# A change to a kernel

A Trainium2 kernel in Tile for eight cores. Each change is traced through the code before it is run; then its result is given, and at the end why.

## The inputs

From the reference program:

~~~python
kernel_name = 'mk_adj_preln_d2_adj_r2_659172'
_drawn_inputs = setup_float32
def setup_float32(seed: int=0):
    np.random.seed(seed)
    _w = jnp.asarray
    def _rec_inputs():
        import jax
        import jax.numpy as jnp
        _gk = jax.random.key(0)
        x = -0.0005207 + 1.001 * jax.random.normal(jax.random.fold_in(_gk, 1), (8192, 128), jnp.float32)
        _a = jax.random.bernoulli(jax.random.fold_in(_gk, 2), 0.00195312, (8192, 8192))
        _a = jnp.logical_or(_a, jnp.swapaxes(_a, -1, -2))
        _a = jnp.logical_or(_a, jnp.eye(8192, dtype=bool))
        _af = _a.astype(jnp.float32)
        adj = _af
        return (x, adj)
    x, adj = _rec_inputs()
    def _L0_gnn_setup():
        import jax, jax.numpy as jnp
        import numpy as np
        N = 4096
        D = 128
        ALPHA = 0.2
        NEG_INF = -9000000000000000.0
        key = jax.random.key(0)
        k1, k2, k3, k4, k5, k6 = jax.random.split(key, 6)
        inputs = jax.random.normal(k1, (N, D), dtype=jnp.float32)
        adj = (jax.random.uniform(k2, (N, N)) < 32.0 / N).astype(jnp.float32)
        adj = jnp.maximum(adj, jnp.eye(N, dtype=jnp.float32))
        cmt_weight = jax.random.uniform(k3, (N, 1), dtype=jnp.float32)
        W = jax.random.normal(k4, (D, D), dtype=jnp.float32) * (1.0 / np.sqrt(D))
        a1 = jax.random.normal(k5, (D, 1), dtype=jnp.float32) * 0.1
        a2 = jax.random.normal(k6, (D, 1), dtype=jnp.float32) * 0.1
        return {'inputs': inputs, 'adj': adj, 'cmt_weight': cmt_weight, 'W': W, 'a1': a1, 'a2': a2}
    _L0_gnn_all = _L0_gnn_setup()
    _L0_gnn_in = {k: v for k, v in _L0_gnn_all.items() if k in ('cmt_weight', 'W', 'a1', 'a2')}
    del _L0_gnn_all
    def _L1_gnn_setup():
        import jax, jax.numpy as jnp
        import numpy as np
        N = 10000
        D = 128
        F = 128
        K = F // 8
        key = jax.random.key(0)
        k1, k2, k3, k4, k5 = jax.random.split(key, 5)
        h = jax.random.normal(k1, (N, D), dtype=jnp.float32)
        adj = jax.random.uniform(k2, (N, N), dtype=jnp.float32)
        W1 = jax.random.normal(k3, (D, K), dtype=jnp.float32) * 0.05
        W2 = jax.random.normal(k4, (K, D, F), dtype=jnp.float32) * 0.05
        b = jax.random.normal(k5, (K, F), dtype=jnp.float32) * 0.05
        return {'h': h, 'adj': adj, 'W1': W1, 'W2': W2, 'b': b}
    _L1_gnn_all = _L1_gnn_setup()
    _L1_gnn_in = {k: v for k, v in _L1_gnn_all.items() if k in ('W1', 'W2', 'b')}
    del _L1_gnn_all
    return {'x': x, 'adj': adj, 'L0_gnn_cmt_weight': _L0_gnn_in['cmt_weight'], 'L0_gnn_W': _L0_gnn_in['W'], 'L0_gnn_a1': _L0_gnn_in['a1'], 'L0_gnn_a2': _L0_gnn_in['a2'], 'L1_gnn_W1': _L1_gnn_in['W1'], 'L1_gnn_W2': _L1_gnn_in['W2'], 'L1_gnn_b': _L1_gnn_in['b']}
def setup_float32(seed=0):
    import zlib
    import numpy as np
    out = dict(_drawn_inputs(seed))
    spreads = {}
    factors = {'L0_gnn_a1': 6.427, 'L1_gnn_b': 6.357}
    for name, (base, spread) in spreads.items():
        noise = np.random.default_rng([zlib.crc32(name.encode()), seed]).standard_normal(out[name].shape)
        drawn = base * np.exp(spread * noise) if base else spread * noise
        out[name] = jnp.asarray(drawn.astype(out[name].dtype))
    for name, factor in factors.items():
        out[name] = (out[name] * factor).astype(out[name].dtype)
    return out
def setup_inputs():
    return {k: jnp.asarray(v).astype(jnp.bfloat16) for k, v in setup_float32(0).items()}
~~~

## The kernel

This version passes the check below.

~~~python
from contextlib import ExitStack
from concourse import mybir
from concourse.masks import make_identity
BF = mybir.dt.bfloat16
F32 = mybir.dt.float32
A = mybir.AluOpType
AF = mybir.ActivationFunctionType
GROUPS = [list(range(8))]
R = 1024
D = 128
K = 16
NA = 6
NB = 2
WA = NA * 128
WB = NB * 128
EPS = 1e-5
TINY = 1e-32
SHIFT = 24.0
BIG = 2.0 ** 126
def input_shard_spec():
    rows = ("core_a", "core_b", "hbm")
    return {"x": (rows, None), "adj": (rows, None)}
def kernel(tc, ins, outs):
    nc = tc.nc
    x, adj, out = ins["x"], ins["adj"], outs[0]
    W, a1, a2 = ins["L0_gnn_W"], ins["L0_gnn_a1"], ins["L0_gnn_a2"]
    W1, W2, b = ins["L1_gnn_W1"], ins["L1_gnn_W2"], ins["L1_gnn_b"]
    unitsA = [(r, (th * 4 + j, th * 4 + j + 1), 0, WA) for th in range(2) for r in range(8) for j in (0, 2)]
    unitsB = [(r, tuple(range(4 * th, 4 * th + 4)), WA, WB) for th in range(2) for r in range(8)]
    units = unitsA + unitsB
    NUA, NU = len(unitsA), len(units)
    with ExitStack() as st:
        st.enter_context(tc.manual_schedule())
        cp = st.enter_context(tc.sbuf_pool(name="const", bufs=1))
        wp = st.enter_context(tc.sbuf_pool(name="work", bufs=2))
        natp = st.enter_context(tc.sbuf_pool(name="nat", bufs=1))
        adjp = st.enter_context(tc.sbuf_pool(name="adjt", bufs=1))
        ep = st.enter_context(tc.sbuf_pool(name="ew", bufs=1))
        tp_ = st.enter_context(tc.psum_pool(name="tps", bufs=1))
        accp = st.enter_context(tc.psum_pool(name="accps", bufs=1))
        NNAT = 9
        NQ = 64
        qorder = [q for q in range(NQ) if q < 32 or q % 4 != 3] + [q for q in range(32, NQ) if q % 4 == 3]
        qpos = {q: i for i, q in enumerate(qorder)}
        nat = {}
        def load(q):
            th, r, Tq = q // 32, (q // 4) % 8, q % 4
            t = natp.tile([128, 2, 512], BF, name=f"nat{q}", offset=(qpos[q] % NNAT) * 2048)
            j0 = r * R + th * 512
            nc.sync.dma_start(out=t[:], in_=adj[Tq * 256:(Tq + 1) * 256, j0:j0 + 512].rearrange("(p s) j -> p s j", s=2))
            nat[q] = t
        xs = cp.tile([128, 8, D], BF, name="xs", tag="xs")
        xr = x[:, :].rearrange("(T p s) d -> p T s d", p=128, s=2)
        Wext = cp.tile([128, 128], BF, name="Wext")
        for g in range(2):
            if g == 1:
                nc.sync.dma_start(out=Wext[:], in_=W[:, :])
            nc.sync.dma_start(out=xs[:, 4 * g:4 * g + 4, :].rearrange("p (T s) d -> p T s d", s=2), in_=xr[:, 2 * g:2 * g + 2])
        a12 = cp.tile([128, 2], BF, name="a12")
        nc.scalar.dma_start(out=a12[:, 1:2], in_=a2[:, :])
        nc.scalar.dma_start(out=a12[:, 0:1], in_=a1[:, :])
        nc.scalar.preload_act_table_set("natural_log_exp_and_others")
        for q in qorder[:NNAT]:
            load(q)
        ident = cp.tile([128, 128], BF, name="ident")
        make_identity(nc, ident[:])
        W1s = cp.tile([128, K], BF, name="W1s")
        W2s = cp.tile([128, K, 128], BF, name="W2s")
        bs = cp.tile([K, 128], BF, name="bs")
        def late_loads():
            nc.sync.dma_start(out=W1s[:], in_=W1[:, :])
            nc.sync.dma_start(out=W2s[:], in_=W2[:, :, :].rearrange("k c f -> c k f"))
            nc.sync.dma_start(out=bs[:], in_=b[:, :])
        eps_t = cp.tile([128, 1], F32, name="eps_t")
        nc.vector.memset(eps_t[:], EPS)
        sh_t = cp.tile([128, 1], F32, name="sh_t")
        nc.vector.memset(sh_t[:], -SHIFT)
        tiny = cp.tile([128, 128], BF, name="tiny")
        nc.vector.memset(tiny[:], TINY)
        mine = cp.tile([128, 9, 130], BF, name="mine", tag="m1")
        nc.vector.memset(mine[:, 8, 128:130], 8.0)
        Wp = cp.tile([128, 8, 9, 130], BF, name="Wp", tag="gather")
        c1 = tc.collective(replica_groups=GROUPS, shared_outs=[Wp[:]], sems=2)
        cc1 = c1.__enter__()
        adjT = {}
        msk = {}
        Pt = {}
        pT = {}
        rings = [0]
        def ring():
            rings[0] += 1
            return (rings[0] - 1) % 4
        def T_pe(q, tag):
            th, r, Tq = q // 32, (q // 4) % 8, q % 4
            if Tq == 0:
                adjT[r, th] = adjp.tile([128, 4, R], BF, name=f"aT{q}")
            ps = tp_.tile([128, 4, 256], BF, name="pT", tag=tag)
            for j in range(4):
                for i in range(2):
                    c = (j // 2) * 256 + j % 2
                    nc.tensor.transpose(ps[:, j, i * 128:(i + 1) * 128], nat[q][:, i, c:c + 255:2], ident[:])
            pT[q] = ps
        def T_evac(q, evac=nc.scalar.copy):
            th, r, Tq = q // 32, (q // 4) % 8, q % 4
            evac(adjT[r, th][:, :, Tq * 256:(Tq + 1) * 256], pT[q][:])
        def T(q, evac=nc.scalar.copy):
            T_pe(q, f"t{ring()}")
            T_evac(q, evac)
            if qpos[q] + NNAT < NQ:
                load(qorder[qpos[q] + NNAT])
        def aT(r, jt, lo, hi):
            return adjT[r, jt // 4][:, jt % 4, lo:hi]
        def unit_view(t, u):
            r, jts, lo, w = units[u]
            return t[:, 0:len(jts) * w].rearrange("p (a b) -> p a b", b=w)
        def mask_src(u):
            r, jts, lo, w = units[u]
            return adjT[r, jts[0] // 4][:, jts[0] % 4:jts[0] % 4 + len(jts), lo:lo + w]
        POFF, MOFF, USZ = 0, 4 * 3072, 3072
        def u_ts(u, n, slot):
            r, jts, lo, w = units[u]
            if n == 0:
                Pt[u] = ep.tile([128, 1536], BF, name=f"P{u}", offset=POFF + slot * USZ)
            nc.vector.tensor_scalar(Pt[u][:, n * w:(n + 1) * w], Rb[:, lo:lo + w], Wp[:, r, jts[n], 129:130], None, op0=A.max)
        def u_mask(u, act, slot):
            msk[u] = ep.tile([128, 1536], BF, name=f"msk{u}", offset=MOFF + slot * USZ)
            if act:
                nc.scalar.activation(unit_view(msk[u], u), mask_src(u), AF.Relu, scale=BIG)
            else:
                nc.vector.tensor_scalar(unit_view(msk[u], u), mask_src(u), 0.0, None, op0=A.is_gt)
        def u_tt(u, act, pool):
            r, jts, lo, w = units[u]
            nw = len(jts) * w
            (nc.gpsimd if pool else nc.vector).tensor_tensor(Pt[u][:, 0:nw], Pt[u][:, 0:nw], msk[u][:, 0:nw], op=A.min if act else A.mult)
        accA = [accp.tile([128, 3, 129], F32, name=f"acc0_{g}", tag=f"a{g}") for g in range(2)]
        accB = accp.tile([128, 2, 129], F32, name="acc0_2", tag="b")
        def acc0(ib):
            return accA[ib // 3][:, ib % 3, :] if ib < NA else accB[:, ib - NA, :]
        started = set()
        def MM(u):
            r, jts, lo, w = units[u]
            for n, jt in enumerate(jts):
                for i in range(w // 128):
                    ib = lo // 128 + i
                    bank = ib // 3
                    nc.tensor.matmul(acc0(ib), Pt[u][:, n * w + i * 128:n * w + (i + 1) * 128], Wp[:, r, jt, 0:129],
                                     start=bank not in started, stop=False, skip_group_check=True)
                    started.add(bank)
        hno = iter((0, 1))
        def ln_stats(src, nt):
            stats = wp.tile([128, nt, 6], F32, name="stats", tag="st")
            mv = wp.tile([128, nt, 2], F32, name="mv", tag="mv")
            rstd = wp.tile([128, nt], F32, name="rstd", tag="rs")
            for t in range(nt):
                nc.vector.bn_stats(stats[:, t, :], src(t))
            for t in range(nt):
                nc.vector.bn_aggr(mv[:, t, :], stats[:, t, :])
            return mv, rstd
        def ln_rstd(mv, rstd):
            nc.scalar.activation(rstd[:], mv[:, :, 1], AF.Ln, bias=eps_t[:, 0:1])
            nc.scalar.activation(rstd[:], rstd[:], AF.Exp, scale=-0.5)
        def ln_norm(src, nt, mv, rstd):
            if nt == 4:
                hn = ep.tile([128, nt, D], BF, name="hn", offset=MOFF + USZ + next(hno) * 1024)
            else:
                hn = wp.tile([128, nt, D], BF, name="hn", tag="hn")
            for t in range(nt):
                nc.vector.tensor_scalar(hn[:, t, :], src(t), mv[:, t, 0:1], rstd[:, t:t + 1], op0=A.subtract, op1=A.mult)
            return hn
        def ln_T(hn, nt, dst):
            ps = tp_.tile([128, nt * 128], BF, name="ph", tag=f"t{ring()}")
            for t in range(nt):
                nc.tensor.transpose(ps[:, t * 128:(t + 1) * 128], hn[:, t, :], ident[:])
            nc.scalar.activation(dst, ps[:], AF.Relu)
        hT = ep.tile([128, R], BF, name="hT", offset=MOFF + 2 * USZ)
        vq = cp.tile([128, 8], F32, name="vq")
        def proj(g):
            ps = tp_.tile([128, 4, 128], F32, name="pwh", tag=f"t{ring()}")
            pf = tp_.tile([128, 4], F32, name="pf", tag=f"t{ring()}")
            for t in range(4):
                nc.tensor.matmul(pf[:, t:t + 1], hT[:, (4 * g + t) * 128:(4 * g + t + 1) * 128], w2c[:], start=(t == 0), stop=(t == 3), skip_group_check=True)
            for t in range(4):
                nc.tensor.matmul(ps[:, t, :], hT[:, (4 * g + t) * 128:(4 * g + t + 1) * 128], Wext[:], start=(t == 0), stop=(t == 3), skip_group_check=True)
            nc.scalar.activation(vq[:, 4 * g:4 * g + 4], pf[:], AF.Exp, scale=0.2)
            nc.scalar.activation(mine[:, 4 * g:4 * g + 4, 129:130].rearrange("p a b -> p (a b)"), pf[:], AF.Exp, scale=0.8, bias=sh_t[:, 0:1])
            nc.vector.tensor_tensor(mine[:, 4 * g:4 * g + 4, 0:128], ps[:], vq[:, 4 * g:4 * g + 4].unsqueeze(2).to_broadcast([128, 4, 128]), op=A.mult)
            nc.vector.tensor_copy(mine[:, 4 * g:4 * g + 4, 128:129].rearrange("p a b -> p (a b)"), vq[:, 4 * g:4 * g + 4])
        def bcast(cc, sem, dst, src):
            return cc.remote_dma_broadcast_einops(dst, src, remote_sem=sem, repeat="R p t f -> S p R t f")
        s0 = lambda t: xs[:, t, :]
        s1 = lambda t: xs[:, 4 + t, :]
        mv0, rs0 = ln_stats(s0, 4)
        ln_rstd(mv0, rs0)
        mv1, rs1 = ln_stats(s1, 4)
        ln_rstd(mv1, rs1)
        psw = tp_.tile([128, 128], BF, name="psw", tag=f"t{ring()}")
        nc.tensor.transpose(psw[:], Wext[:], ident[:])
        WT = cp.tile([128, 128], BF, name="WT")
        nc.vector.tensor_copy(WT[:], psw[:])
        T(0)
        hn0 = ln_norm(s0, 4, mv0, rs0)
        psa = tp_.tile([128, 2], F32, name="psa", tag=f"t{ring()}")
        nc.tensor.matmul(psa[:], WT[:], a12[:], start=True, stop=True)
        ln_T(hn0, 4, hT[:, 0:512])
        w2c = cp.tile([128, 1], BF, name="w2c")
        nc.vector.tensor_copy(w2c[:], psa[:, 1:2])
        hn1 = ln_norm(s1, 4, mv1, rs1)
        w1bc = cp.tile([128, 128], BF, name="w1bc")
        nc.vector.tensor_copy(w1bc[:], psa[:, 0:1].to_broadcast([128, 128]))
        proj(0)
        inc0 = bcast(cc1, cc1.sems[0], Wp[:, :, 0:4, :], mine[:, 0:4, :])
        ln_T(hn1, 4, hT[:, 512:1024])
        T(1, nc.vector.tensor_copy)
        proj(1)
        T(2)
        pse = tp_.tile([128, 128], F32, name="pse", tag=f"t{ring()}")
        for t in range(8):
            nc.tensor.matmul(pse[:], hT[:, t * 128:(t + 1) * 128], Wext[:], start=(t == 0), stop=(t == 7))
        nc.vector.tensor_copy(mine[:, 8, 0:128], pse[:])
        inc1 = bcast(cc1, cc1.sems[1], Wp[:, :, 4:9, :], mine[:, 4:9, :])
        Rb = cp.tile([128, R], BF, name="Rb")
        for g in range(2):
            ps = tp_.tile([128, 512], F32, name="pr", tag=f"t{ring()}")
            nc.tensor.matmul(ps[:], w1bc[:], hT[:, g * 512:(g + 1) * 512], start=True, stop=True)
            nc.scalar.activation(Rb[:, g * 512:(g + 1) * 512], ps[:], AF.Exp, scale=-0.8, bias=sh_t[:, 0:1])
            nc.vector.tensor_scalar(Rb[:, g * 512:(g + 1) * 512], Rb[:, g * 512:(g + 1) * 512], 1.0, None, op0=A.min)
        cc1.wait_inc(cc1.sems[0], inc0, acquire=[Wp[:, :, 0:4, :]])
        cc1.wait_inc(cc1.sems[1], inc1, acquire=[Wp[:, :, 4:9, :]])
        esum = cp.tile([128, 129], BF, name="esum")
        x1 = None
        nodeT, h2T, px, Gs, sends, rec, lnst, hns, tmp, mxs = {}, {}, {}, {}, {}, {}, {}, {}, {}, {}
        KK = K // 2
        state = {}
        acc1 = []
        ops = []
        class Op:
            def __init__(self, eng, dur, prio, fn, deps=(), acq=None, reads=(), lat=None):
                self.eng, self.dur, self.prio, self.fn, self.acq, self.reads = eng, dur, prio, fn, acq, reads
                self.deps = [d for d in deps if d is not None]
                self.lat = {"PE": 0.25, "ACT": 0.17, "DVE": 0.14, "POOL": 0.16, "NET": 0.0, "SP": 2.1}[eng] if lat is None else lat
                self.start = self.end = self.slot = None
                self.left = 0
                for o in reads:
                    o.left += 1
                ops.append(self)
        def schedule(free_at, slots):
            free = dict(free_at)
            pool = {c: [(0.0, i) for i in range(n)] for c, n in slots.items()}
            todo = list(ops)
            order = []
            while todo:
                best = {}
                for o in todo:
                    if any(d.end is None for d in o.deps) or (o.acq and not pool[o.acq]):
                        continue
                    t = max([free[o.eng]] + [d.end + (d.lat if d.eng != o.eng else 0.0) for d in o.deps])
                    if o.acq:
                        t = max(t, min(pool[o.acq])[0])
                    k = best.get(o.eng)
                    if k is None:
                        best[o.eng] = [t, [(t, o)]]
                    else:
                        k[0] = min(k[0], t)
                        k[1].append((t, o))
                eng, (t0, cand) = min(best.items(), key=lambda e: e[1][0])
                t, o = min((c for c in cand if c[0] <= t0 + 0.02), key=lambda c: -c[1].prio)
                o.start, o.end = t, t + o.dur
                if o.acq:
                    e = min(pool[o.acq])
                    pool[o.acq].remove(e)
                    o.slot = e[1]
                free[eng] = o.end
                for w in o.reads:
                    w.left -= 1
                    w.last = max(getattr(w, "last", 0.0), o.end + o.lat)
                    if w.left == 0:
                        pool[w.acq].append((w.last, w.slot))
                order.append(o)
                todo.remove(o)
            return sorted(order, key=lambda o: o.start)
        evac_op = {}
        loads = {}
        for i, q in enumerate(qorder):
            if i < 3:
                evac_op[q] = None
                continue
            if i >= NNAT + 3:
                loads[q] = Op("SP", 0.79, 900 - i, lambda q=q: load(q), deps=[loads["pe", qorder[i - NNAT]]])
            t = Op("PE", 0.57, 600 - i, None, deps=[loads.get(q)], acq="t")
            loads["pe", q] = t
            t.fn = lambda q=q, t=t: T_pe(q, f"t{t.slot}")
            evac_op[q] = Op("ACT", 0.93, 600 - i, lambda q=q: T_evac(q), deps=[t], reads=[t])
        lateW = Op("SP", 3.0, 0, late_loads, deps=[loads[qorder[-1]]])
        Wdep = {}
        for th, t in ((0, 14.5), (1, 18.5)):
            Wdep[th] = Op("NET", 0.0, 0, lambda: None)
            Wdep[th].end = t
            ops.remove(Wdep[th])
        mmA, mmB, uop = [], [], {}
        for u, (r, jts, lo, w) in enumerate(units):
            isA = u < NUA
            n = u if isA else u - NUA
            th = jts[0] // 4
            g4 = 4 * (th * 8 + r)
            src = [evac_op[g4 + i] for i in ((0, 1, 2) if isA else (3,))]
            pool = (n % 2 == 1 and n < NUA - 3) if isA else (n % 2 == 1 and n < 14)
            act = not pool and (not isA or n >= 28)
            if pool and isA:
                lastpool = u
            pr = 900 - n if isA else 500 - n
            gate = [] if isA else [mmA[-4]]
            t1 = Op("DVE", 0.36 if isA else 0.22, pr, None, deps=[Wdep[th]] + gate, acq="P")
            t1.fn = lambda u=u, t=t1: u_ts(u, 0, t.slot)
            ts = [t1] + [Op("DVE", 0.36 if isA else 0.22, pr, lambda u=u, i=i: u_ts(u, i, None), deps=[t1]) for i in range(1, len(jts))]
            nw = len(jts) * w
            m = Op("ACT" if act else "DVE", 0.1 + nw * 0.00083 if act else 0.09 + nw * 0.00026, pr, None, deps=src + [t1], acq="m")
            m.fn = lambda u=u, m=m, a=act: u_mask(u, a, m.slot)
            t = uop[u] = Op("POOL" if pool else "DVE", nw * 0.00203 if pool else 0.1 + nw * 0.00053, pr, lambda u=u, a=act, p=pool: u_tt(u, a, p), deps=ts + [m], reads=[m])
            mm = Op("PE", 0.07 * nw / 128, pr, lambda u=u: MM(u), deps=[t], reads=[t1])
            (mmA if isA else mmB).append(mm)
        def f_esum():
            ps = tp_.tile([128, 129], F32, name="pes", tag=f"t{es.slot}")
            for r in range(8):
                nc.tensor.matmul(ps[:], ident[:], Wp[:, r, 8, 0:129], start=(r == 0), stop=(r == 7))
            state["pes"] = ps
        es = Op("PE", 0.57, 610, f_esum, deps=[mmA[20]], acq="t")
        es2 = Op("ACT", 0.25, 1000, lambda: nc.scalar.copy(esum[:], state["pes"][:]), deps=[es], reads=[es])
        def f_cx():
            c1.__exit__(None, None, None)
            state["Xp"] = [natp.tile([128, 8, 2, 128], BF, name=f"Xp{g}", offset=4096 * g) for g in range(4)]
            state["cx"] = tc.collective(replica_groups=GROUPS, shared_outs=[t[:] for t in state["Xp"]], sems=4)
            state["cc"] = state["cx"].__enter__()
        cxop = Op("POOL", 0.5, 2000, f_cx, deps=[loads["pe", qorder[-1]], uop[lastpool]])
        xalloc = []
        def f_tiny(ts):
            def f():
                for ib in ts:
                    nc.tensor.matmul(acc0(ib), tiny[:], esum[:], start=False, stop=True, skip_group_check=True)
                if not xalloc:
                    xalloc.append(cp.tile([128, 8, D], F32, name="x1", tag="m1"))
            return f
        def warm(n, prio, deps, tag):
            def f():
                wt = accp.tile([128, 512], F32, name="warm", tag=tag)
                for _ in range(n):
                    nc.tensor.matmul(wt[:], ident[:], Rb[:, 0:512], start=True, stop=True)
            return Op("PE", 0.28 * n, prio, f, deps=deps)
        tinyA = Op("PE", 0.42, 1000, f_tiny(range(6)), deps=mmA + [es2])
        tinyB = Op("PE", 0.14, 1000, f_tiny(range(6, 8)), deps=mmB + [es2])
        arrive, l1ops, node_op = {}, [], {}
        relu_op = {}
        pxe = {}
        def xv(g):
            return xalloc[0][:, 2 * g:2 * g + 2, :]
        def build_chain(g):
            pr = 1000 + 10 * (3 - g)
            ts = (2 * g, 2 * g + 1)
            tiny_op = tinyA if g < 3 else tinyB
            def f_recip():
                rec[g] = wp.tile([128, 2], F32, name="rec", tag="rec")
                for n, ib in enumerate(ts):
                    nc.vector.reciprocal(rec[g][:, n:n + 1], acc0(ib)[:, 128:129])
            def f_relu():
                for n, ib in enumerate(ts):
                    nc.scalar.activation(xalloc[0][:, ib, :], acc0(ib)[:, 0:128], AF.Relu, scale=rec[g][:, n:n + 1])
            def f_add():
                nc.vector.tensor_tensor(xv(g), xv(g), xs[:, 2 * g:2 * g + 2, :], op=A.add)
            def f_stats():
                lnst[g] = ln_stats(lambda t: xalloc[0][:, 2 * g + t, :], 2)
            def f_norm():
                hns[g] = ln_norm(lambda t: xalloc[0][:, 2 * g + t, :], 2, *lnst[g])
            def f_T():
                tmp[g] = tp_.tile([128, 256], BF, name="ph", tag=f"t{oT.slot}")
                for t in range(2):
                    nc.tensor.transpose(tmp[g][:, t * 128:(t + 1) * 128], hns[g][:, t, :], ident[:])
            def f_h2():
                h2T[g] = cp.tile([128, 256], BF, name=f"h2T{g}")
                nc.scalar.activation(h2T[g][:], tmp[g][:], AF.Relu)
            def f_node():
                state["pn", g] = tp_.tile([K, 256], F32, name="pn", tag=f"t{on.slot}")
                nc.tensor.matmul(state["pn", g][:], W1s[:], h2T[g][:], start=True, stop=True)
            def f_nodecp():
                nT = cp.tile([K, 256], BF, name=f"nodeT{g}")
                nc.scalar.copy(nT[:], state["pn", g][:])
                nodeT[ts[0]], nodeT[ts[1]] = nT[:, 0:128], nT[:, 128:256]
            o1 = Op("DVE", 0.16, pr, f_recip, deps=[tiny_op])
            relu_op[g] = Op("ACT", 0.52, pr, f_relu, deps=[o1])
            o2 = Op("DVE", 0.36, pr, f_add, deps=[relu_op[g]])
            o3 = Op("DVE", 0.72, pr, f_stats, deps=[o2])
            o4 = Op("ACT", 0.45, pr, lambda: ln_rstd(*lnst[g]), deps=[o3])
            o5 = Op("DVE", 0.54, pr, f_norm, deps=[o4])
            oT = Op("PE", 0.2, pr, f_T, deps=[o5], acq="t")
            oh = Op("ACT", 0.28, pr, f_h2, deps=[oT], reads=[oT])
            on = Op("PE", 0.14, pr - 5, f_node, deps=[oh, lateW], acq="t")
            oc = Op("ACT", 0.28, pr - 50, f_nodecp, deps=[on], reads=[on])
            node_op[g] = oc
            if g < 3:
                pxo = Op("PE", 0.0, pr, lambda: None, deps=[oh, cxop] + ([pxe[0]] if g == 2 else []), acq="t" if g == 1 else None, lat=0.0)
            else:
                pxo = Op("PE", 0.0, pr, lambda: None, deps=[oh, relu_op[3]], lat=0.0)
            def px_tile():
                if g == 1:
                    return tp_.tile([128, 2, 128], F32, name="px1", tag=f"t{pxo.slot}")
                return accp.tile([128, 2, 128], F32, name=f"px{g}", tag="b" if g == 3 else "d")
            bcs, cps, gms = [], [], []
            for k2 in range(KK):
                def f_bc(k2=k2):
                    pb = tp_.tile([128, 2, 256], F32, name="pb", tag=f"t{bcs[k2].slot}")
                    for i in range(2):
                        k = 2 * k2 + i
                        nc.tensor.matmul(pb[:, i, :], W1s[:, k:k + 1].to_broadcast([128, 128]), h2T[g][:], start=(i == 0), stop=(i == 1), skip_group_check=True)
                    state["pb", g, k2] = pb
                def f_cp(k2=k2):
                    sl = cps[k2].slot
                    if sl == 0:
                        G = natp.tile([128, 2, 256], BF, name=f"G{g}{k2}", offset=17408)
                    else:
                        G = wp.tile([128, 2, 256], BF, name=f"G{g}{k2}", tag=f"G{sl}", bufs=1)
                    nc.scalar.copy(G[:], state["pb", g, k2][:])
                    Gs[g, k2] = G
                def f_mul(k2=k2):
                    nc.vector.tensor_tensor(Gs[g, k2][:], Gs[g, k2][:], h2T[g][:].unsqueeze(1).to_broadcast([128, 2, 256]), op=A.mult)
                def f_gm(k2=k2):
                    if k2 == 0:
                        px[g] = px_tile()
                    for i in range(2):
                        k = 2 * k2 + i
                        for t in range(2):
                            nc.tensor.matmul(px[g][:, t, :], Gs[g, k2][:, i, t * 128:(t + 1) * 128], W2s[:, k, :],
                                             start=(k == 0 and t == 0), stop=(k == K - 1), skip_group_check=True)
                b_ = Op("PE", 0.28, pr - 1, f_bc, deps=[oh, lateW, cxop], acq="t")
                c_ = Op("ACT", 0.5, pr - 1, f_cp, deps=[b_, cxop], acq="G", reads=[b_])
                m_ = Op("DVE", 0.35, pr - 1, f_mul, deps=[c_])
                g_ = Op("PE", 0.29, pr, f_gm, deps=[m_, pxo] + gms[-1:], reads=[c_])
                bcs.append(b_)
                cps.append(c_)
                gms.append(g_)
            def f_mx():
                mxs[g] = natp.tile([128, 2, 128], BF, name=f"mx{g}", offset=16384 + g % 2 * 512)
                nc.scalar.copy(mxs[g][:], px[g][:])
            pxe[g] = Op("ACT", 0.28, pr, f_mx, deps=gms, reads=[pxo] if g == 1 else [])
            def f_send():
                sends[g] = bcast(state["cc"], state["cc"].sems[g], state["Xp"][g][:], mxs[g][:])
            sd = Op("POOL", 0.1, 1500, f_send, deps=[pxe[g], cxop])
            arrive[g] = Op("NET", 5.5, 0, lambda: state["cc"].wait_inc(state["cc"].sems[g], sends[g], acquire=[state["Xp"][g][:]]), deps=[sd])
        def l1(g, ib, r):
            if not acc1:
                acc1.extend(accp.tile([128, 4, 128], F32, name=f"acc1_{i}", tag=f"a{i}") for i in range(2))
            for i in range(2):
                bank = ("L1", ib // 4)
                nc.tensor.matmul(acc1[ib // 4][:, ib % 4, :], aT(r, 2 * g + i, ib * 128, (ib + 1) * 128), state["Xp"][g][:, r, i, :],
                                 start=bank not in started, stop=False, skip_group_check=True)
                started.add(bank)
        warm(6, 990, [tinyA], "d")
        for g in range(4):
            build_chain(g)
        for g in range(3):
            for ib in range(8):
                for hf in range(2):
                    def f(g=g, ib=ib, hf=hf):
                        for r in range(4 * hf, 4 * hf + 4):
                            l1(g, ib, r)
                    Op("PE", 0.57, 100 - 10 * g - ib, f, deps=[arrive[g], relu_op[2]])
        for o in schedule({"PE": 12.0, "ACT": 12.5, "DVE": 13.2, "POOL": 12.0, "NET": 0.0, "SP": 18.0}, {"t": 4, "P": 4, "m": 3, "G": 3}):
            o.fn()
        x1 = xalloc[0]; print("SIM", "T63", loads["pe", 63].start, "mm", [round(m.start,1) for m in mmA[::4]], "tinyA", tinyA.start, "arr", [arrive[g].start for g in range(4)], "tinyB", tinyB.start, "end", max(o.end for o in ops))
        state["cx"].__exit__(None, None, None)
        og = cp.tile([128, 8, 8, D], BF, name="og", tag="gather")
        c2 = tc.collective(replica_groups=GROUPS, shared_outs=[og[:]], sems=4)
        cc2 = c2.__enter__()
        mo = cp.tile([128, 8, D], BF, name="mo", tag="xs")
        for pc in range(4):
            for ib in (2 * pc, 2 * pc + 1):
                nc.tensor.matmul(acc1[ib // 4][:, ib % 4, :], nodeT[ib], bs[:], start=False, stop=False, skip_group_check=True)
                for r in range(8):
                    l1(3, ib, r)
            lo = (2 * pc) % 4
            nc.vector.scalar_tensor_tensor(mo[:, 2 * pc:2 * pc + 2, :], acc1[pc // 2][:, lo:lo + 2, :], 0.0, x1[:, 2 * pc:2 * pc + 2, :], op0=A.max, op1=A.add)
            inc = bcast(cc2, cc2.sems[pc], og[:, :, 2 * pc:2 * pc + 2, :], mo[:, 2 * pc:2 * pc + 2, :])
            cc2.wait_inc(cc2.sems[pc], inc, acquire=[og[:, :, 2 * pc:2 * pc + 2, :]])
        c2.__exit__(None, None, None)
        for pc in range(4):
            o = out[:, :].rearrange("(r T p s) d -> T p r (s d)", r=8, p=128, s=2)[pc]
            for g, eng in enumerate((nc.sync, nc.scalar)):
                eng.dma_start(out=o[:, 4 * g:4 * g + 4, :], in_=og[:, 4 * g:4 * g + 4, 2 * pc:2 * pc + 2, :].rearrange("p r s d -> p r (s d)"))
~~~

## The check

Each version is built for the chip and then run in the instruction-level simulator with its race detector on. The run must end, and the outputs must be finite and agree with the reference within bounds. A version can fail by a data race, a semaphore race, a deadlock, NaN or inf, wrong values, a read of memory that it has not written, or a refusal by the build. The simulator fills memory that was never written with NaN and refuses most reads of bytes that still belong to an earlier tile. Tile gives a tile its slot at its first write; tiles of one tag take their slots in the order in which the code first writes them, while other ready work may be reordered; a deadlock over slots is found when the kernel is built.

## Change 1, to the kernel above

~~~diff
--- before.py
+++ after.py
@@ -1,5 +1,5 @@
 from contextlib import ExitStack
-from concourse import mybir
+from concourse import bass, mybir
 from concourse.masks import make_identity
 BF = mybir.dt.bfloat16
 F32 = mybir.dt.float32
@@ -36,6 +36,7 @@
         natp = st.enter_context(tc.sbuf_pool(name="nat", bufs=1))
         adjp = st.enter_context(tc.sbuf_pool(name="adjt", bufs=1))
         ep = st.enter_context(tc.sbuf_pool(name="ew", bufs=1))
+        drp = st.enter_context(tc.tile_pool(name="dram", bufs=1, space=bass.MemoryType.DRAM))
         tp_ = st.enter_context(tc.psum_pool(name="tps", bufs=1))
         accp = st.enter_context(tc.psum_pool(name="accps", bufs=1))
         NNAT = 9
@@ -380,7 +381,7 @@
                 state["pn", g] = tp_.tile([K, 256], F32, name="pn", tag=f"t{on.slot}")
                 nc.tensor.matmul(state["pn", g][:], W1s[:], h2T[g][:], start=True, stop=True)
             def f_nodecp():
-                nT = cp.tile([K, 256], BF, name=f"nodeT{g}")
+                nT = state["nT", g] = cp.tile([K, 256], BF, name=f"nodeT{g}")
                 nc.scalar.copy(nT[:], state["pn", g][:])
                 nodeT[ts[0]], nodeT[ts[1]] = nT[:, 0:128], nT[:, 128:256]
             o1 = Op("DVE", 0.16, pr, f_recip, deps=[tiny_op])
@@ -392,7 +393,7 @@
             oT = Op("PE", 0.2, pr, f_T, deps=[o5], acq="t")
             oh = Op("ACT", 0.28, pr, f_h2, deps=[oT], reads=[oT])
             on = Op("PE", 0.14, pr - 5, f_node, deps=[oh, lateW], acq="t")
-            oc = Op("ACT", 0.28, pr - 50, f_nodecp, deps=[on], reads=[on])
+            oc = Op("ACT", 0.28, pr - 5, f_nodecp, deps=[on], reads=[on])
             node_op[g] = oc
             if g < 3:
                 pxo = Op("PE", 0.0, pr, lambda: None, deps=[oh, cxop] + ([pxe[0]] if g == 2 else []), acq="t" if g == 1 else None, lat=0.0)
@@ -403,6 +404,11 @@
                     return tp_.tile([128, 2, 128], F32, name="px1", tag=f"t{pxo.slot}")
                 return accp.tile([128, 2, 128], F32, name=f"px{g}", tag="b" if g == 3 else "d")
             bcs, cps, gms = [], [], []
+            def f_store():
+                state["nd", g] = drp.tile([K, 256], BF, name=f"nd{g}")
+                nc.sync.dma_start(out=state["nd", g][:], in_=state["nT", g][:])
+            if g > 0:
+                os_ = Op("SP", 0.6, 2000, f_store, deps=[oc])
             for k2 in range(KK):
                 def f_bc(k2=k2):
                     pb = tp_.tile([128, 2, 256], F32, name="pb", tag=f"t{bcs[k2].slot}")
@@ -428,6 +434,19 @@
                         for t in range(2):
                             nc.tensor.matmul(px[g][:, t, :], Gs[g, k2][:, i, t * 128:(t + 1) * 128], W2s[:, k, :],
                                              start=(k == 0 and t == 0), stop=(k == K - 1), skip_group_check=True)
+                def f_ld(k2=k2):
+                    sl = cps[k2].slot
+                    G = ep.tile([128, 2, 256], BF, name=f"G{g}{k2}", offset=(POFF if sl < 4 else MOFF - 4 * USZ) + sl * USZ + 2048)
+                    nd = state["nd", g][2 * k2:2 * k2 + 2, :].rearrange("k n -> (k n)").unsqueeze(0).to_broadcast([128, 512])
+                    nc.sync.dma_start(out=G[:].rearrange("p k n -> p (k n)"), in_=nd)
+                    Gs[g, k2] = G
+                if g > 0:
+                    c_ = Op("SP", 0.6, 2000 - k2, f_ld, deps=[os_, cxop], acq="N")
+                    m_ = Op("DVE", 0.35, pr - 1, f_mul, deps=[c_])
+                    g_ = Op("PE", 0.29, pr, f_gm, deps=[m_, pxo, lateW] + gms[-1:], reads=[c_])
+                    cps.append(c_)
+                    gms.append(g_)
+                    continue
                 b_ = Op("PE", 0.28, pr - 1, f_bc, deps=[oh, lateW, cxop], acq="t")
                 c_ = Op("ACT", 0.5, pr - 1, f_cp, deps=[b_, cxop], acq="G", reads=[b_])
                 m_ = Op("DVE", 0.35, pr - 1, f_mul, deps=[c_])
@@ -461,7 +480,7 @@
                         for r in range(4 * hf, 4 * hf + 4):
                             l1(g, ib, r)
                     Op("PE", 0.57, 100 - 10 * g - ib, f, deps=[arrive[g], relu_op[2]])
-        for o in schedule({"PE": 12.0, "ACT": 12.5, "DVE": 13.2, "POOL": 12.0, "NET": 0.0, "SP": 18.0}, {"t": 4, "P": 4, "m": 3, "G": 3}):
+        for o in schedule({"PE": 12.0, "ACT": 12.5, "DVE": 13.2, "POOL": 12.0, "NET": 0.0, "SP": 18.0}, {"t": 4, "P": 4, "m": 3, "G": 3, "N": 7}):
             o.fn()
         x1 = xalloc[0]; print("SIM", "T63", loads["pe", 63].start, "mm", [round(m.start,1) for m in mmA[::4]], "tinyA", tinyA.start, "arr", [arrive[g].start for g in range(4)], "tinyB", tinyB.start, "end", max(o.end for o in ops))
         state["cx"].__exit__(None, None, None)
~~~

### Trace

1. The diff, hunk by hunk.
 - Import: `bass` is added, for `bass.MemoryType.DRAM`.
 - Pool: `drp`, a DRAM pool with `bufs=1`.
 - `f_nodecp`: the [16, 256] tile also gets the name `state["nT", g]`.
 - `oc`: priority moves from `pr - 50` to `pr - 5`.
 - `f_store`/`os_`: for g > 0, an SP DMA from `nT` to the DRAM tile `nd{g}`.
 - `f_ld` and the `if g > 0` branch: for g = 1..3 the matmul broadcast `f_bc` and copy `f_cp` are replaced by an SP DMA from `nd{g}` into a G tile in pool `ep`, at an offset inside the P and mask slots. `f_mul` and `f_gm` remain.
 - `schedule`: a new slot class `"N": 7`.

2. Names and writers. `f_ld` reads `state["nd", g]`, written by `f_store`, which reads `state["nT", g]`, written by `f_nodecp`. The Op deps are `os_` on `oc` and `c_` on `os_`, so the emission order is copy, store, loads. For g = 0 no store and no load exist, and the old path stays. Every new name is bound before use.

3. Are the load shapes legal? `nd[2*k2:2*k2+2, :]` is two rows of 256, flattened to 512 contiguous elements, then broadcast to [128, 512] with step 0. The destination is [128, 2, 256] flattened to [128, 512]. At k2 = 0 rows 0–1, at k2 = 3 rows 6–7, at k2 = 7 rows 14–15, the last of K = 16. The Trainium skill allows a DMA source to repeat an element and forbids only a repeated destination. Both sides are bf16, so no cast is needed on the SP queue. The slowest dim is 128 on both sides. Legal.

4. Are the values the same? The old path broadcast column k of W1s against `h2T`, giving node[k, n] on every partition, copied to bf16. The new path takes `pn` = W1s.T @ h2T, copied to bf16, and replicates row k. Index i of G is k = 2*k2 + i in both. `f_gm` reads `Gs[g, k2][:, i, ...]` with `W2s[:, k, :]`, so the product is unchanged.

5. Is the DRAM round trip ordered? The loads read bytes the store writes on the same SP queue. The Trainium skill's DMA page says that two DMAs through one engine are not ordered and that the completion semaphore is needed. `nd{g}` is a tile of a Tile pool, so its write and reads are tracked and a wait follows. The three, `nd1`..`nd3`, do not share one slot. This closes.

6. PSUM. For g > 0 no `pb` is taken from the "t" ring, so pressure falls. `px1` still takes a t slot through `pxo` and returns it through `pxe[1]`. `px2` still waits on `pxe[0]` for tag "d", and `px3` uses "b" after `relu_op[3]`. `lateW` was reached through `b_`; the new `g_` lists it directly, so `W2s` is loaded first.

7. The N slots in the Python model. `c_` acquires N, and `g_` has `reads=[c_]`, so a slot is returned after its `f_gm`. The eighth load of g = 1 waits for the first gm. N is a separate class from "P" and "m".

8. Addresses. POFF = 0, USZ = 3072, MOFF = 12288, so `MOFF - 4 * USZ` = 0 and both arms give sl*3072 + 2048. Slot 0 is bytes 2048–3072, slot 3 is 11264–12288, slot 4 is 14336–15360, slot 6 is 20480–21504. Each G is 2*256*2 = 1024 bytes, so it takes the last kilobyte of each P slot (0–3) and mask slot (4–6). The end, 21504, equals the existing end of the mask area, so the space fits.

9. Which bytes do the units use there? An A unit has nw = 2*768 = 1536 elements, 3072 bytes, the whole slot. A B unit has nw = 4*256 = 1024 elements, 2048 bytes, so its accesses stop where G begins. All A units precede `tinyA`, which precedes every chain and hence every `c_`. Byte for byte, G and the B units are disjoint.

10. Are they disjoint as tiles? `Pt[u] = ep.tile([128, 1536], BF, ..., offset=POFF + slot * USZ)` and `msk[u] = ep.tile([128, 1536], ...)` carry the full 3072 bytes for B units too. So a G tile lies inside the declared extent of the Pt or msk tile of its slot. A tile takes its place at its first write, and an earlier tile is released only after all its accessors.

11. Are B units alive while G tiles are? B starts after `mmA[-4]`. Its DVE work is 4*0.22 = 0.88 for the scalars, plus 0.36 mask for a pool unit (1.24), or plus 0.64 multiply for the others (1.52). With 7 pool units and 9 others this is about 8.7 + 13.7 = 22.4 us, at priority 500 − n, below the chains. The chain of g = 1 reaches `oc` about 6 us after `tinyA` (op times near 4.3 us plus latencies). About half of B should therefore remain when the first seven loads go out, 0.6 us apart, and more B units run beside g = 2.

12. The middle trip, by hand. Take a load into N slot s at SP time T. Its mul can start no earlier than T + 0.6 + 2.1 = T + 2.7. Seven loads within 4.2 us cover all four P and all three mask slots. In that window the DVE has B scalars ready, and a B unit begins every 1.5 us or so, taking a P slot and a mask slot chosen with no regard to N. So some `u_ts(u', 0, slot)` is emitted after the load of G in that slot and before `f_mul` of that G.

13. What does that emission mean? The first write of Pt[u'] claims bytes that G still holds. G's release needs `f_mul` on the DVE and `f_gm` on the PE. `tc.manual_schedule()` makes the DVE issue its instructions in the order written, and `f_mul` stands behind that `u_ts`. So `u_ts` waits for G's release, and the release waits for an instruction behind `u_ts`: a cycle. The reverse overlap, G loaded while Pt[u] is alive, makes the SP load wait for `MM(u)`; that alone need not be a cycle, since `MM(u)` may precede the gm on the PE.

14. Is this certain? It rests on ownership going by the declared tile. If overlap at explicit offsets went only by bytes touched, step 9 would clear the change. Nothing printed shows two simultaneously live tiles sharing declared bytes: `hn` and `hT` are finished before masks take their slots, and Xp, mx and the old G replace dead nat tiles. The passing code therefore does not exercise the case.

15. Remaining places. For g = 3, `tinyB` has all B units behind it, so those G tiles meet no live P or mask. The raised priority of `oc` only moves it earlier, and its t slot comes back sooner.

16. Weighing. The DRAM round trip, shapes, values and PSUM close. The one fault is the G tile inside the 3072-byte extent of live B tiles. Under tile ownership it closes a cycle on the DVE, found at build. A refused read of reclaimed bytes is the second form, and a pass by byte-level tracking remains possible. The forecast is a deadlock over slots.

Verdict before the run: it deadlocks (chance of passing: 36 in 100).

### Result

The version deadlocked.

~~~text
concourse.bass_interp.DeadlockException: Deadlock detected!
Tile P40_1937 (needed by I-1938, InstTensorScalarPtr from kernel.py::125) is waiting for a slot of tag 'offset=3072 bytes=3072 bufs=1 align_bytes=32' of pool 'ew' (bufs=1); live tiles on the bytes of that tag's free slots: G11_1907.
Tile G12_1917 (needed by I-1918, InstDMACopy from kernel.py::441) is waiting for a slot of tag 'offset=8192 bytes=1024 bufs=1 align_bytes=32' of pool 'ew' (bufs=1); live tiles on the bytes of that tag's free slots: P38_1843.
If tiles on the same bytes must be live at the same time, give one of them other bytes, for example with offset= or a larger ring window.
Core 0, ins I-1931, InstDMACopy from kernel.py::441 deadlocked waiting for instruction I-1918, InstDMACopy from kernel.py::441 to start in instruction I-1931
Core 0, ins I-1936, InstDMACopy from kernel.py::409 deadlocked waiting for instruction I-1931, InstDMACopy from kernel.py::441 to start in instruction I-1936
Core 0, ins I-1947, InstTensorTensor from kernel.py::428 deadlocked waiting for instruction I-1938, InstTensorScalarPtr from kernel.py::125 to start in instruction I-1947
Core 0, ins I-1951, InstDMACopy from kernel.py::441 deadlocked waiting for instruction I-1936, InstDMACopy from kernel.py::409 to complete in instruction I-1951
Core 0, ins I-1952, InstTensorTensor from kernel.py::135 deadlocked waiting for instruction I-1947, InstTensorTensor from kernel.py::428 to start in instruction I-1952
Core 0, ins I-1954, InstMatmult from kernel.py::435 deadlocked waiting for instruction I-1947, InstTensorTensor from kernel.py::428 to complete in instruction I-1954
Core 0, ins I-1955, InstMatmult from kernel.py::435 deadlocked waiting for instruction I-1947, InstTensorTensor from kernel.py::428 to complete in instruction I-1955
Core 0, ins I-1955, InstMatmult from kernel.py::435 deadlocked waiting for instruction I-1954, InstMatmult from kernel.py::435 to start in instruction I-1955
[cut]
~~~

## Trying a fix

Steps 10 to 13 found this fault. P40, from 3072 for 3072 bytes, waits for G11; I-1947 from line 428 waits for P40's write I-1938, so G11 stays live. G12 at 8192 waits for P38. B units must declare only their 2048 bytes, masks included.

~~~diff
--- before.py
+++ after.py
@@ -122,8 +122,8 @@
             r, jts, lo, w = units[u]
             if n == 0:
-                Pt[u] = ep.tile([128, 1536], BF, name=f"P{u}", offset=POFF + slot * USZ)
+                Pt[u] = ep.tile([128, len(jts) * w], BF, name=f"P{u}", offset=POFF + slot * USZ)
             nc.vector.tensor_scalar(Pt[u][:, n * w:(n + 1) * w], Rb[:, lo:lo + w], Wp[:, r, jts[n], 129:130], None, op0=A.max)
         def u_mask(u, act, slot):
-            msk[u] = ep.tile([128, 1536], BF, name=f"msk{u}", offset=MOFF + slot * USZ)
+            msk[u] = ep.tile([128, len(units[u][1]) * units[u][3]], BF, name=f"msk{u}", offset=MOFF + slot * USZ)
             if act:
                 nc.scalar.activation(unit_view(msk[u], u), mask_src(u), AF.Relu, scale=BIG)
~~~

A units still declare 1536 elements; B units declare 1024, ending where G begins in all seven slots, so neither waits for the other. A units finish before tinyA. No space is added, and every slice of a B tile ends by element 1024. The risk is a fault hidden by this one: the DRAM round trip, a changed order around the rings, or the broadcast read. The dependencies and slot returns appear to close, so a pass is likely. Chance of passing: 85 in 100.

The patched version passed the check.

The run confirms that the shorter B extents cure the fault; the patched version was not run on a chip. It gives up no overlap and no part of the change. The two lines were tried together, so neither is proven alone. The first try's "B units must declare only their 2048 bytes" is too strict: the message also offers "other bytes", so placing G on bytes that no live tile declares would remove these waits too, if the memory has room for it; that was not tried.

## Why change 1 failed

The rule comes from the message: a tile waits for its slot while another live tile lies on the slot's bytes. The whole declared extent counts, not the bytes accessed. In the kernel before the change, the G tiles lay in the pools `natp` and `wp`, away from `ew`, so no G shared declared bytes with a live P or mask tile.

On a chip. The build stops while the instructions are being ordered, so no program exists and nothing reaches a chip.

The trace in hindsight. Steps 10 and 13 hold, and the run of the patched version bears them out. Step 12's slot reasoning also fits.

Step 9, "`tinyA`, which precedes every chain", is false as a dependency: g = 3 depends on `tinyB` (`tinyA if g < 3 else tinyB`). Step 11, "op times near 4.3 us" up to `oc`, is false: the ten durations sum to 3.65, and 4.25 only with the store's 0.6.

Step 14's doubt, ownership by declared tile or by bytes touched, is settled for the declared tile. Step 13's reverse overlap, a load waiting for a live P tile, also occurred.

To carry over. When a change places a tile by `offset=` on bytes that another tile may hold, such as the unused tail of its slot, compare the declared shapes, not the accessed bytes, and check whether any instruction needed to free the one stands behind the other's first write.
